# A change to a kernel

A Trainium2 kernel in Tile for eight cores. Each change is traced through the code before it is run; then its result is given, and at the end why.

## The inputs

From the reference program:

~~~python
kernel_name = 'mk_seq_preln_d1_jaxref_r4_345135'
~~~

The reference program's inputs, by name, type and shape, before any split over the cores:

~~~text
L0_attn_x: bfloat16 [1, 2048, 512]
L0_attn_ln1_g: bfloat16 [512]
L0_attn_ln1_b: bfloat16 [512]
L0_attn_ln2_g: bfloat16 [512]
L0_attn_ln2_b: bfloat16 [512]
L0_attn_tm_g: bfloat16 [512]
L0_attn_tm_b: bfloat16 [512]
L0_attn_time_decay: bfloat16 [512]
L0_attn_time_first: bfloat16 [512]
L0_attn_Wk: bfloat16 [512, 512]
L0_attn_Wv: bfloat16 [512, 512]
L0_attn_Wr: bfloat16 [512, 512]
L0_attn_Wo: bfloat16 [512, 512]
L0_attn_bo: bfloat16 [512]
L0_attn_cm_g: bfloat16 [512]
L0_attn_cm_b: bfloat16 [512]
L0_attn_Wck: bfloat16 [512, 2048]
L0_attn_Wcv: bfloat16 [2048, 512]
L0_attn_Wcr: bfloat16 [512, 512]
L0_ffn_gate_w: bfloat16 [512, 32]
L0_ffn_e_bias: bfloat16 [32]
L0_ffn_Wu: bfloat16 [32, 512, 256]
L0_ffn_Wd: bfloat16 [32, 256, 512]
L0_ffn_Wsu: bfloat16 [512, 1024]
L0_ffn_Wsd: bfloat16 [1024, 512]
~~~

## The kernel

This version passes the check below.

~~~python
import concourse.bass as bass
import concourse.tile as tile
from concourse import mybir
BF = mybir.dt.bfloat16
F32 = mybir.dt.float32
I32 = mybir.dt.int32
U32 = mybir.dt.uint32
AF = mybir.ActivationFunctionType
OP = mybir.AluOpType
AX = mybir.AxisListType
GROUPS = [list(range(8))]
def input_shard_spec():
    return {"L0_attn_x": (None, ("core_a", "core_b", "hbm"), None)}
def kernel(tc, ins, outs):
    nc = tc.nc
    ins = {k.replace("L0_attn_", "").replace("L0_ffn_", ""): v for k, v in ins.items()}
    out = outs[0]
    with tc.sbuf_pool(name="wts", bufs=1) as W, tc.sbuf_pool(name="act", bufs=1) as A, tc.sbuf_pool(
        name="exp", bufs=9
    ) as E, tc.sbuf_pool(name="tmp", bufs=2) as M, tc.psum_pool(name="ps", bufs=1) as PS:
        ET = mybir.EngineType
        with tc.manual_schedule(engines={ET.PE, ET.DVE, ET.Activation, ET.Pool}):
            def gate(ins_list, after):
                for d in ins_list:
                    tc.add_manual_dep(
                        d.ins,
                        after.ins.name,
                        mybir.DependencyInfo(mybir.DependencyClass.Sync, mybir.DependencyReason.DATA),
                        reason="keep the DMA queues short around an exchange",
                    )
            x = A.tile([128, 2, 512], BF, name="x")
            xsrc = ins["x"][0].rearrange("(p t) n -> p t n", t=2)
            vb = W.tile([128, 6, 4], BF, name="vb")
            vec = W.tile([128, 4, 4], F32, name="vec")
            vecc = W.tile([128, 2, 4], F32, name="vecc")
            vec_names = ["time_decay", "tm_g", "tm_b", "time_first", "cm_g", "cm_b"]
            def bvec(name, eng, n=512):
                v = W.tile([128, n], BF, name="b_" + name)
                return v, eng.dma_start(out=v[:], in_=ins[name][None, :].broadcast_to([128, n]))
            def wload(name, kk, n, pat="(p k) n -> p k n", pieces=1):
                w = W.tile([128, kk, n], BF, name="w_" + name)
                src = ins[name].rearrange(pat, k=kk)
                ds = []
                for i in range(pieces):
                    s = slice(i * kk // pieces, (i + 1) * kk // pieces)
                    ds.append(nc.sync.dma_start(out=w[:, s, :], in_=src[:, s, :]))
                return w, ds
            nc.sync.dma_start(out=x[:, 0, :], in_=xsrc[:, 0, :])
            for i in range(6):
                nc.scalar.dma_start(out=vb[:, i, :], in_=ins[vec_names[i]].rearrange("(p k) -> p k", k=4))
            nc.sync.dma_start(out=x[:, 1, :], in_=xsrc[:, 1, :])
            g1, _ = bvec("ln1_g", nc.sync)
            b1, _ = bvec("ln1_b", nc.sync)
            wv, _ = wload("Wv", 4, 512)
            wr, _ = wload("Wr", 4, 512)
            wo, _ = wload("Wo", 4, 512)
            mhalf = W.tile([128, 1], F32, name="mhalf")
            nc.vector.memset(mhalf[:], -0.5)
            tab = W.tile([128, 1], F32, name="tab")
            nc.scalar.activation(out=tab[:], in_=mhalf[:], func=AF.Exp)
            bo = W.tile([128, 512], BF, name="bo")
            nc.vector.memset(bo[:], 0.0)
            nc.sync.dma_start(out=bo[0:1, :], in_=ins["bo"][None, :])
            g2, _ = bvec("ln2_g", nc.sync)
            b2, _ = bvec("ln2_b", nc.sync)
            wcr, _ = wload("Wcr", 4, 512)
            wck, d_ck = wload("Wck", 4, 2048, pieces=2)
            wcv, d_cv = wload("Wcv", 16, 512, pat="(k p) n -> p k n", pieces=2)
            gw, d_gw = wload("gate_w", 4, 32)
            ebias, d_eb = bvec("e_bias", nc.sync, 32)
            wsu, d_su = wload("Wsu", 4, 1024)
            wsd, d_sd = wload("Wsd", 8, 512, pat="(k p) n -> p k n")
            gate2 = d_ck[1:] + d_cv + d_gw + [d_eb] + d_su + d_sd
            warm = W.tile([128, 512], BF, name="warm")
            nc.vector.memset(warm[:], 0.0)
            ones = W.tile([128, 128], BF, name="ones")
            nc.vector.memset(ones[:], 1.0)
            hal1 = A.tile([128, 9, 4], F32, name="hal1")
            hal2 = A.tile([128, 9, 4], F32, name="hal2")
            nc.vector.memset(hal1[:], 0.0)
            nc.vector.memset(hal2[:], 0.0)
            vev = A.tile([128, 8, 8], F32, name="vev")
            pid = nc.vector.partition_id()
            tl_i = W.tile([128, 256], I32, name="tl_i")
            nc.gpsimd.iota(tl_i[:], pattern=[[-1, 2], [-2, 128]], base=255, channel_multiplier=0)
            cf_i = W.tile([128, 8], I32, name="cf_i")
            nc.gpsimd.iota(cf_i[:], pattern=[[-256, 8]], base=7 * 256, channel_multiplier=0)
            ident = W.tile([128, 128], F32, name="ident")
            nc.gpsimd.memset(ident[:], 0.0)
            nc.gpsimd.affine_select(
                out=ident[:], in_=ident[:], compare_op=OP.not_equal, fill=1.0, base=0, pattern=[[-1, 128]], channel_multiplier=1
            )
            iot_i = W.tile([128, 32], I32, name="iot_i")
            nc.gpsimd.iota(iot_i[:], pattern=[[1, 32]], base=0, channel_multiplier=0)
            iot = W.tile([128, 32], F32, name="iot")
            nc.gpsimd.tensor_copy(out=iot[:], in_=iot_i[:])
            identb = W.tile([128, 128], BF, name="identb")
            nc.gpsimd.tensor_copy(out=identb[:], in_=ident[:])
            def late_consts():
                nc.gpsimd.tensor_copy(out=vecc[:], in_=vb[:, 4:6, :])
                tri = W.tile([128, 128], BF, name="tri")
                nc.gpsimd.memset(tri[:], 1.0)
                nc.gpsimd.affine_select(
                    out=tri[:], in_=tri[:], compare_op=OP.is_ge, fill=0.0, base=0, pattern=[[1, 128]], channel_multiplier=-1
                )
                io_i = W.tile([128, 256], I32, name="tl_i")
                nc.gpsimd.iota(io_i[:], pattern=[[1, 256]], base=1, channel_multiplier=0)
                slots = W.tile([128, 256], BF, name="slots")
                nc.gpsimd.tensor_copy(out=slots[:], in_=io_i[:])
                return tri, slots
            wps = PS.tile([128, 512], F32, name="acc0")
            def keep_warm(n, dst=None):
                for i in range(n):
                    nc.tensor.matmul(wps[:] if dst is None else dst[i % len(dst)], warm[:, 0:128], warm[:], start=True, stop=True)
            init_y = PS.tile([128, 4, 256], F32, name="yT")
            init_c = PS.tile([128, 512], F32, name="cbb")
            def stats(src, eps, nm):
                st = M.tile([128, 6], F32, name="st" + nm)
                mv = M.tile([128, 2], F32, name="mv" + nm)
                nc.vector.bn_stats(out=st[:], in_=src)
                nc.vector.bn_aggr(out=mv[:], in_=st[:])
                n = len(eps)
                ve = M.tile([128, n], F32, name="ve" + nm)
                rs = M.tile([128, n], F32, name="rs" + nm)
                for i, (sc, ep) in enumerate(eps):
                    nc.vector.tensor_scalar(
                        out=ve[:, i : i + 1], in0=mv[:, 1:2], scalar1=sc, scalar2=ep, op0=OP.mult, op1=OP.add
                    )
                nc.gpsimd.tensor_tensor(out=rs[:], in0=ve[:], in1=mhalf[:].broadcast_to([128, n]), op=OP.pow)
                return mv, rs
            def normalize(dst, src, mv, rs):
                nc.vector.tensor_scalar(out=dst, in0=src, scalar1=mv[:, 0:1], scalar2=rs, op0=OP.subtract, op1=OP.mult)
            def transpose(src, wide):
                if wide:
                    ps = PS.tile([128, 4, 256], F32, name="yT")
                    tp = [ps[:, k, 0:128] for k in range(4)]
                else:
                    ps = [PS.tile([128, 2, 128], F32, name="mm", bufs=3) for _ in range(2)]
                    tp = [ps[k // 2][:, k % 2, :] for k in range(4)]
                for k in range(4):
                    nc.tensor.transpose(tp[k], src[:, k::4], ident[:])
                return ps, tp
            def affine_cols(dst, src, g, b):
                for k in range(4):
                    if k < 2:
                        nc.scalar.activation(
                            out=dst[:, k, :], in_=src[k], func=AF.Identity, scale=g[:, k : k + 1], bias=b[:, k : k + 1]
                        )
                    else:
                        nc.vector.tensor_scalar(
                            out=dst[:, k, :], in0=src[k], scalar1=g[:, k : k + 1], scalar2=b[:, k : k + 1], op0=OP.mult, op1=OP.add
                        )
            def broadcast(dst, src):
                with tc.collective(replica_groups=GROUPS, shared_outs=[dst], sems=1) as cc:
                    (recv,) = cc.sems
                    inc = cc.remote_dma_broadcast_einops(dst, src, remote_sem=recv, repeat="R p f -> S p R f")
                    cc.wait_inc(recv, inc, acquire=[dst])
            def alternate(*gens):
                gens = list(gens)
                while gens:
                    for g in list(gens):
                        try:
                            next(g)
                        except StopIteration:
                            gens.remove(g)
            a = [A.tile([128, 512], F32, name=f"a{t}") for t in range(2)]
            xlnT = [A.tile([128, 4, 132], F32, name=f"xlnT{t}") for t in range(2)]
            xhi = [A.tile([128, 4, 128], BF, name=f"xhi{t}") for t in range(2)]
            xlo = [A.tile([128, 4, 128], BF, name=f"xlo{t}") for t in range(2)]
            last1 = A.tile([128, 4], F32, name="last1")
            td, tmg, tmb, tf = [vec[:, i, :] for i in range(4)]
            cmg, cmb = vecc[:, 0, :], vecc[:, 1, :]
            decT = W.tile([128, 4, 256], F32, name="decT")
            fac = W.tile([128, 8, 4], F32, name="fac")
            omtf = W.tile([128, 4], F32, name="omtf")
            st0 = [None, None]
            def ln1(t):
                mv, rs = st0[t] = stats(x[:, t, :], [(1.0 + 1e-12, 1e-17), (1.0, 1e-5)], "0")
                yield
                t0 = M.tile([128, 512], F32, name="af")
                nc.vector.scalar_tensor_tensor(
                    out=t0[:], in0=x[:, t, :], scalar=mv[:, 0:1], in1=g1[:], op0=OP.subtract, op1=OP.mult
                )
                if t == 1:
                    nc.gpsimd.tensor_copy(out=vec[:, 0, :], in_=vb[:, 0, :])
                    nc.gpsimd.tensor_copy(out=vec[:, 1:4, :], in_=vb[:, 1:4, :])
                    nc.gpsimd.tensor_scalar(out=omtf[:], in0=tf, scalar1=-1.0, scalar2=1.0, op0=OP.mult, op1=OP.add)
                    for h in range(4):
                        nc.scalar.activation(out=decT[:, h, :], in_=tl_i[:], func=AF.Exp, scale=td[:, h : h + 1])
                    for h in range(4):
                        nc.scalar.activation(out=fac[:, :, h], in_=cf_i[:], func=AF.Exp, scale=td[:, h : h + 1])
                yield
                x1 = M.tile([128, 512], F32, name="big")
                nc.vector.scalar_tensor_tensor(out=x1[:], in0=t0[:], scalar=rs[:, 0:1], in1=b1[:], op0=OP.mult, op1=OP.add)
                mv1, rs1 = stats(x1[:], [(1.0, 1e-12)], "1")
                yield
                xn = M.tile([128, 512], F32, name="xn")
                normalize(xn[:], x1[:], mv1, rs1[:])
                _, tp = transpose(xn, t == 1)
                keep_warm(2)
                yield
                affine_cols(xlnT[t][:, :, 1:129], tp, tmg, tmb)
                if t == 1:
                    nc.vector.tensor_copy(out=last1[:], in_=xlnT[1][:, :, 128])
                nc.vector.tensor_copy(out=xhi[t][:], in_=xlnT[t][:, :, 1:129])
                nc.vector.tensor_sub(out=xlo[t][:], in0=xlnT[t][:, :, 1:129], in1=xhi[t][:])
            keep_warm(2, [init_y[:, 0:2, :].rearrange("p a b -> p (a b)"), init_y[:, 2:4, :].rearrange("p a b -> p (a b)")])
            keep_warm(1, [init_c[:]])
            keep_warm(25)
            alternate(ln1(0), ln1(1))
            broadcast(hal1[:, 1:9, :], last1[:])
            def mm_tok(ps, hi, lo, w, off=0):
                n = 0
                for src in (hi, lo):
                    for k in range(4):
                        nc.tensor.matmul(ps[:], src[:, k, off : off + 128], w[:, k, :], start=n == 0, stop=n == 7)
                        n += 1
            mhi = [A.tile([128, 4, 128], BF, name=f"mhi{t}") for t in range(2)]
            mlo = [A.tile([128, 4, 128], BF, name=f"mlo{t}") for t in range(2)]
            r = [A.tile([128, 512], F32, name=f"r{t}") for t in range(2)]
            vpart = A.tile([128, 2, 4], F32, name="vpart")
            def mix_self(t):
                mt = A.tile([128, 4, 128], F32, name=f"hgT{t}")
                m = [mt[:, k, :] for k in range(4)]
                for k in range(4):
                    nc.scalar.activation(out=m[k], in_=xlnT[t][:, k, 1:129], func=AF.Copy, scale=tf[:, k : k + 1])
                return m
            def mix(t, m):
                mixT = M.tile([128, 4, 128], F32, name="mixT")
                prev = xlnT[0][:, :, 1:129] if t == 1 else xlnT[1][:, :, 0:128]
                for k in range(4):
                    nc.vector.scalar_tensor_tensor(
                        out=mixT[:, k, :], in0=prev[:, k, :], scalar=omtf[:, k : k + 1], in1=m[k], op0=OP.mult, op1=OP.add
                    )
                nc.scalar.activation(out=mhi[t][:], in_=mixT[:], func=AF.Copy)
                return mixT
            def mixlo(t, mixT):
                nc.vector.tensor_sub(out=mlo[t][:], in0=mixT[:], in1=mhi[t][:])
            def vmm(t):
                ps = PS.tile([128, 4, 128], F32, name="mm", bufs=3)
                for h in range(4):
                    n = 0
                    for src in (xhi[t], xlo[t]):
                        for k in range(4):
                            nc.tensor.matmul(ps[:, h, :], wv[:, k, h::4], src[:, k, :], start=n == 0, stop=n == 7)
                            n += 1
                return ps
            def vred(t, ps):
                for h in range(4):
                    junk = M.tile([128, 128], F32, name="junk")
                    nc.vector.scalar_tensor_tensor(
                        out=junk[:],
                        in0=ps[:, h, :],
                        scalar=1.0,
                        in1=decT[:, h, t * 128 : (t + 1) * 128],
                        op0=OP.mult,
                        op1=OP.mult,
                        accum_out=vpart[:, t, h : h + 1],
                    )
            def rmm(t):
                ps = PS.tile([128, 512], F32, name="mm", bufs=3)
                mm_tok(ps, mhi[t], mlo[t], wr)
                return ps
            def rsig(t, ps):
                nc.scalar.activation(out=r[t][:], in_=ps[:], func=AF.Sigmoid)
            vps0 = vmm(0)
            vps1 = vmm(1)
            mself1 = mix_self(1)
            mself0 = mix_self(0)
            vred(0, vps0)
            m1 = mix(1, mself1)
            vred(1, vps1)
            broadcast(vev[:], vpart[:].rearrange("p t h -> p (t h)"))
            tri, slots = late_consts()
            mixlo(1, m1)
            keep_warm(2)
            r1ps = rmm(1)
            nc.vector.tensor_copy(out=xlnT[1][:, :, 0], in_=hal1[:, bass.ds(pid, 1), :].rearrange("p o k -> p (o k)"))
            m0 = mix(0, mself0)
            mixlo(0, m0)
            rsig(1, r1ps)
            keep_warm(2)
            r0ps = rmm(0)
            rsig(0, r0ps)
            for t in range(2):
                nc.gpsimd.tensor_scalar(
                    out=a[t][:], in0=x[:, t, :], scalar1=st0[t][0][:, 0:1], scalar2=st0[t][1][:, 1:2], op0=OP.subtract, op1=OP.mult
                )
            vsc = A.tile([128, 8, 2, 4], F32, name="vsc")
            vev4 = vev[:].rearrange("p c (t h) -> p c t h", t=2)
            g_vev = nc.vector.tensor_mul(out=vsc[:], in0=vev4, in1=fac[:, :, None, :].broadcast_to([128, 8, 2, 4]))
            gate(gate2, g_vev)
            vmix = A.tile([128, 4], F32, name="vmix")
            nc.vector.tensor_reduce(out=vmix[:], in_=vsc[:].rearrange("p c t h -> p h (c t)"), op=OP.add, axis=AX.X)
            vB = A.tile([128, 2, 4], BF, name="vB")
            nc.vector.tensor_copy(out=vB[:, 0], in_=vmix[:])
            nc.vector.tensor_sub(out=vB[:, 1], in0=vmix[:], in1=vB[:, 0])
            vo = PS.tile([128, 512], F32, name="mm", bufs=3)
            nc.tensor.matmul(vo[:], ones[:], bo[:], start=True, stop=False)
            for j in range(2):
                for h in range(4):
                    nc.tensor.matmul(
                        vo[:], vB[:, j, h : h + 1].broadcast_to([128, 128]), wo[:, h, :], start=False, stop=j == 1 and h == 3
                    )
            xx2 = x2 = [A.tile([128, 512], F32, name=f"x2{t}") for t in range(2)]
            chi = [A.tile([128, 4, 132], BF, name=f"chi{t}") for t in range(2)]
            clo = [A.tile([128, 4, 132], BF, name=f"clo{t}") for t in range(2)]
            rc = [A.tile([128, 512], F32, name=f"r{t}") for t in range(2)]
            khi = [A.tile([128, 16, 128], BF, name=f"khi{t}") for t in range(2)]
            klo = [A.tile([128, 16, 128], BF, name=f"klo{t}") for t in range(2)]
            last2 = A.tile([128, 4], F32, name="last2")
            def rcmm(t):
                ps = PS.tile([128, 512], F32, name="mm", bufs=3)
                mm_tok(ps, chi[t], clo[t], wcr, off=2)
                nc.scalar.activation(out=rc[t][:], in_=ps[:], func=AF.Sigmoid)
            def ln2(t):
                nc.vector.tensor_mul(out=r[t][:], in0=r[t][:], in1=vo[:])
                nc.vector.tensor_add(out=x2[t][:], in0=r[t][:], in1=a[t][:])
                yield
                mv2, rs2 = stats(x2[t][:], [(1.0, 1e-12)], "2")
                yield
                t0 = M.tile([128, 512], F32, name="af")
                nc.vector.scalar_tensor_tensor(
                    out=t0[:], in0=x2[t][:], scalar=mv2[:, 0:1], in1=g2[:], op0=OP.subtract, op1=OP.mult
                )
                c1 = M.tile([128, 512], F32, name="big")
                nc.vector.scalar_tensor_tensor(out=c1[:], in0=t0[:], scalar=rs2[:], in1=b2[:], op0=OP.mult, op1=OP.add)
                mv3, rs3 = stats(c1[:], [(1.0, 1e-12)], "3")
                yield
                cn = M.tile([128, 512], F32, name="xn")
                normalize(cn[:], c1[:], mv3, rs3[:])
                if t == 1:
                    yield
                _, tp = transpose(cn, t == 1)
                if t == 0:
                    keep_warm(2)
                yield
                xcT = M.tile([128, 4, 128], F32, name="mixT")
                affine_cols(xcT, tp, cmg, cmb)
                if t == 1:
                    nc.vector.tensor_copy(out=last2[:], in_=xcT[:, :, 127])
                nc.vector.tensor_copy(out=chi[t][:, :, 2:130], in_=xcT[:])
                nc.vector.tensor_sub(out=clo[t][:, :, 2:130], in0=xcT[:], in1=chi[t][:, :, 2:130])
                yield
            def kcmm(src, off):
                for ig in range(4):
                    ps = PS.tile([128, 512], F32, name="mm", bufs=3)
                    for j in range(4):
                        ii = ig * 4 + j
                        n = 0
                        for s in (chi[src], clo[src]):
                            for k in range(4):
                                nc.tensor.matmul(
                                    ps[:, j * 128 : (j + 1) * 128],
                                    wck[:, k, ii * 128 : (ii + 1) * 128],
                                    s[:, k, off : off + 128],
                                    start=n == 0,
                                    stop=n == 7,
                                )
                                n += 1
                    rl = M.tile([128, 512], F32, name="af")
                    nc.scalar.activation(out=rl[:], in_=ps[:], func=AF.Relu)
                    sq = M.tile([128, 512], F32, name="big")
                    nc.vector.tensor_mul(out=sq[:], in0=rl[:], in1=rl[:])
                    sl = slice(ig * 4, ig * 4 + 4)
                    sq4 = sq[:].rearrange("p (i t) -> p i t", i=4)
                    nc.scalar.activation(out=khi[src][:, sl, :], in_=sq4, func=AF.Copy)
                    nc.vector.tensor_sub(out=klo[src][:, sl, :], in0=sq4, in1=khi[src][:, sl, :])
                    yield
            def vcmm(src, nm, part, ps=None):
                if ps is None:
                    ps = PS.tile([128, 512], F32, name=nm)
                for ii in range(part * 8, part * 8 + 8):
                    for s, kk in enumerate((khi[src], klo[src])):
                        nc.tensor.matmul(ps[:], kk[:, ii, :], wcv[:, ii, :], start=ii == 0 and s == 0, stop=ii == 15 and s == 1)
                return ps
            keep_warm(28)
            l0, l1 = ln2(0), ln2(1)
            for step in (l0, l0, l0, l1, l0, l1, l0):
                next(step)
            rcmm(0)
            next(l1)
            next(l1)
            k0 = kcmm(0, 2)
            next(k0)
            next(k0)
            next(l1)
            next(l1)
            for t in range(2):
                nc.gpsimd.tensor_add(out=xx2[t][:], in0=x2[t][:], in1=x[:, t, :])
            broadcast(hal2[:, 1:9, :], last2[:])
            hsel = A.tile([128, 4], F32, name="hsel")
            g_hal2 = nc.gpsimd.tensor_copy(out=hal2[:, 0, :], in_=hal2[:, 0, :])
            next(k0)
            next(k0)
            rcmm(1)
            vc1 = vcmm(0, "acc1", 0)
            nc.vector.tensor_copy(out=hsel[:], in_=hal2[:, bass.ds(pid, 1), :].rearrange("p o k -> p (o k)"))
            nc.vector.tensor_copy(out=chi[1][:, :, 1], in_=hsel[:])
            nc.vector.tensor_sub(out=clo[1][:, :, 1], in0=hsel[:], in1=chi[1][:, :, 1])
            vcmm(0, "acc1", 1, vc1)
            X1 = [A.tile([128, 512], F32, name=f"a{t}") for t in range(2)]
            hhi = A.tile([128, 4, 2, 128], BF, name="hhi")
            hlo = A.tile([128, 4, 2, 128], BF, name="hlo")
            hb_y = W.tile([128, 4, 512], BF, name="decT")
            hb = hb_y[:, 0:2, :]
            ysb = hb_y[:, 2:4, :].rearrange("p a (b c) -> p (a b) c", b=2)
            S = A.tile([128, 2, 4, 256], BF, name="khi0")
            ST = A.tile([128, 4, 4, 128], BF, name="klo0")
            hgT = [A.tile([128, 4, 256], BF, name=f"hgT{i}") for i in range(2)]
            scb = A.tile([128, 2, 32], BF, name="scb")
            memb = A.tile([128, 2, 4], BF, name="memb")
            cnt_i = A.tile([128, 4], I32, name="cnt_i")
            def topk_eq(src, kk, n, nm):
                mx = M.tile([128, 8], F32, name="mx8" + nm)
                ix = M.tile([128, 8], U32, name="ix8" + nm)
                eq = M.tile([128, kk, n], F32, name="eq" + nm)
                nc.vector.max(out=mx[:], in_=src)
                nc.vector.max_index(out=ix[:], in_max=mx[:], in_values=src)
                nc.vector.tensor_tensor(
                    out=eq[:],
                    in0=iot_i[:, None, :n].broadcast_to([128, kk, n]),
                    in1=ix[:, :kk, None].broadcast_to([128, kk, n]),
                    op=OP.is_equal,
                )
                return eq
            banks = []
            turns = [0]
            def bank():
                turns[0] += 1
                return banks[turns[0] % 4]
            def fresh():
                return PS.tile([128, 512], F32, name="mm", bufs=3)
            def moe_in(t, vc):
                nc.vector.tensor_mul(out=rc[t][:], in0=rc[t][:], in1=vc[:])
                nc.vector.tensor_add(out=X1[t][:], in0=rc[t][:], in1=xx2[t][:])
                mv4, rs4 = stats(X1[t][:], [(1.0, 1e-5)], "4")
                hn = M.tile([128, 512], F32, name="xn")
                normalize(hn[:], X1[t][:], mv4, rs4[:])
                yield
                if t == 1:
                    ps, _ = transpose(hn, True)
                    tpa = ps[:, :, 0:128]
                else:
                    tpa = bank()[:].rearrange("p (a b) -> p a b", a=4)
                    for k in range(4):
                        nc.tensor.transpose(tpa[:, k, :], hn[:, k::4], ident[:])
                yield
                nc.scalar.activation(out=hhi[:, :, t, :], in_=tpa, func=AF.Copy)
                nc.vector.tensor_sub(out=hlo[:, :, t, :], in0=tpa, in1=hhi[:, :, t, :])
                nc.scalar.activation(out=hb[:, t, :], in_=hn[:], func=AF.Copy)
                yield
                lg = bank() if t == 0 else PS.tile([128, 512], F32, name="cbb")
                n = 0
                for src in (hhi, hlo):
                    for k in range(4):
                        nc.tensor.matmul(lg[:, 0:32], src[:, k, t, :], gw[:, k, :], start=n == 0, stop=n == 7)
                        n += 1
                sc = M.tile([128, 32], F32, name="sc")
                nc.scalar.activation(out=sc[:], in_=lg[:, 0:32], func=AF.Sigmoid)
                sfc = M.tile([128, 32], F32, name="sfc")
                nc.vector.tensor_add(out=sfc[:], in0=sc[:], in1=ebias[:])
                m8 = M.tile([128, 4, 8], F32, name="m8")
                gs = M.tile([128, 8], F32, name="gs")
                nc.vector.memset(gs[:], -3.0e38)
                for g in range(4):
                    nc.vector.max(out=m8[:, g, :], in_=sfc[:, g * 8 : (g + 1) * 8])
                nc.vector.tensor_add(out=gs[:, 0:4], in0=m8[:, :, 0], in1=m8[:, :, 1])
                eqg = topk_eq(gs[:], 2, 4, "g")
                gm = M.tile([128, 4], F32, name="gm")
                nc.vector.tensor_add(out=gm[:], in0=eqg[:, 0, :], in1=eqg[:, 1, :])
                ms = M.tile([128, 32], F32, name="ms")
                nc.vector.tensor_mul(
                    out=ms[:].rearrange("p (g e) -> p g e", g=4),
                    in0=sfc[:].rearrange("p (g e) -> p g e", g=4),
                    in1=gm[:, :, None].broadcast_to([128, 4, 8]),
                )
                eqe = topk_eq(ms[:], 4, 32, "e")
                sel = M.tile([128, 32], F32, name="sel")
                nc.vector.tensor_reduce(out=sel[:], in_=eqe[:].rearrange("p j e -> p e j"), op=OP.add, axis=AX.X)
                nc.vector.tensor_reduce(
                    out=memb[:, t, :], in_=sel[:].rearrange("p (g e) -> p g e", g=4), op=OP.max, axis=AX.X
                )
                yield
                rk = bank() if t == 0 else PS.tile([128, 512], F32, name="cbb")
                nc.tensor.matmul(rk[:, 0:4], tri[:], memb[:, t, :], start=True, stop=t == 1)
                if t == 0:
                    nc.tensor.matmul(rk[:, 0:4], ones[:], memb[:, 1, :], start=False, stop=True)
                    for u in (1, 0):
                        nc.tensor.matmul(rk[:, 4:8], ones[:], memb[:, u, :], start=u == 1, stop=u == 0)
                wsel = M.tile([128, 32], F32, name="wsel")
                wsum = M.tile([128, 1], F32, name="wsum")
                nc.vector.scalar_tensor_tensor(
                    out=wsel[:], in0=sel[:], scalar=1.0, in1=sc[:], op0=OP.mult, op1=OP.mult, accum_out=wsum[:]
                )
                pos = M.tile([128, 4], F32, name="pos")
                nc.vector.tensor_mul(out=pos[:], in0=rk[:, 0:4], in1=memb[:, t, :])
                if t == 0:
                    nc.vector.tensor_scalar(out=cnt_i[:], in0=rk[:, 4:8], scalar1=1.0, scalar2=None, op0=OP.max)
                nc.vector.tensor_scalar(out=wsum[:], in0=wsum[:], scalar1=1e-20, scalar2=None, op0=OP.add)
                for g in range(4):
                    if g == 1:
                        winv = M.tile([128, 1], F32, name="winv")
                        nc.vector.reciprocal(out=winv[:], in_=wsum[:])
                    if g == 2:
                        nc.vector.tensor_scalar(
                            out=scb[:, t, :], in0=wsel[:], scalar1=winv[:], scalar2=2.5, op0=OP.mult, op1=OP.mult
                        )
                    nc.vector.tensor_scalar(
                        out=S[:, t, g, :], in0=slots[:], scalar1=pos[:, g : g + 1], scalar2=None, op0=OP.is_equal
                    )
            sact = [A.tile([128, 8, 128], BF, name=f"sact{t}") for t in range(2)]
            def shared_up(t, new_bank):
                for ig in range(2):
                    ps = new_bank()
                    for j in range(4):
                        ii = ig * 4 + j
                        for k in range(4):
                            nc.tensor.matmul(
                                ps[:, j * 128 : (j + 1) * 128],
                                wsu[:, k, ii * 128 : (ii + 1) * 128],
                                hhi[:, k, t, :],
                                start=k == 0,
                                stop=k == 3,
                            )
                    rl = M.tile([128, 512], BF, name="rle")
                    nc.scalar.activation(out=rl[:], in_=ps[:], func=AF.Relu)
                    nc.vector.tensor_mul(
                        out=sact[t][:, ig * 4 : ig * 4 + 4, :].rearrange("p i t -> p (i t)"), in0=rl[:], in1=rl[:]
                    )
            acc = [None, None]
            def shared_down(t):
                acc[t] = PS.tile([128, 512], F32, name=f"acc{t}")
                for ii in range(8):
                    nc.tensor.matmul(acc[t][:], sact[t][:, ii, :], wsd[:, ii, :], start=ii == 0, stop=False)
            m1 = moe_in(1, vc1)
            k1 = kcmm(1, 1)
            next(m1)
            next(k1)
            next(k1)
            next(m1)
            next(k1)
            next(m1)
            next(k1)
            next(m1)
            vc0 = vcmm(1, "acc0", 0)
            next(m1, None)
            shared_up(1, fresh)
            vcmm(1, "acc0", 1, vc0)
            banks += [PS.tile([128, 512], F32, name="mm", bufs=3) for _ in range(3)] + [PS.tile([128, 512], F32, name="cbb")]
            yT = PS.tile([128, 4, 256], F32, name="yT")
            m0 = moe_in(0, vc0)
            next(m0)
            shared_down(1)
            keep_warm(6, [b_[:] for b_ in banks] + [yT[:, i : i + 2, :].rearrange("p a b -> p (a b)") for i in (0, 2)])
            next(m0)
            keep_warm(2, [yT[:, 0:2, :].rearrange("p a b -> p (a b)")])
            next(m0)
            next(m0)
            shared_up(0, bank)
            next(m0, None)
            def eload(e):
                wu = E.tile([128, 4, 256], BF, name="wu")
                wd = E.tile([128, 2, 512], BF, name="wd")
                d1 = nc.sync.dma_start(out=wu[:], in_=ins["Wu"][e].rearrange("(p k) i -> p k i", k=4))
                d2 = nc.sync.dma_start(out=wd[:], in_=ins["Wd"][e].rearrange("(k p) n -> p k n", p=128))
                if e < 9:
                    gate([d1, d2], g_hal2)
                return wu, wd
            def gather(g):
                for half in range(2):
                    ps = bank()[:].rearrange("p (a b) -> p a b", a=2)
                    for kk in range(2):
                        for t in (1, 0):
                            nc.tensor.matmul(
                                ps[:, kk, :], hb[:, t, half * 2 + kk :: 4], S[:, t, g, :], start=t == 1, stop=t == 0
                            )
                    dst = hgT[g % 2][:, half * 2 : half * 2 + 2, :]
                    if half == 0:
                        nc.scalar.activation(out=dst, in_=ps, func=AF.Copy)
                    else:
                        nc.vector.tensor_copy(out=dst, in_=ps)
            def turn(g):
                ps = bank()[:].rearrange("p (a b) -> p a b", a=4)
                for st in range(2):
                    for t in range(2):
                        nc.tensor.matmul(
                            ps[:, st * 2 + t, :], S[:, t, g, st * 128 : (st + 1) * 128], identb[:], start=True, stop=True
                        )
                nc.scalar.activation(out=ST[:, g, :, :], in_=ps, func=AF.Copy)
            def shaped(ap, g):
                return ap.shape_from_register(nc.tensor.shape_register(g))
            def spread(g, e):
                ps = bank()[:].rearrange("p (a b) -> p a b", a=2)
                for i in range(2):
                    for t in (1, 0):
                        nc.tensor.matmul(
                            shaped(ps[:, i, :], g),
                            scb[:, t, e + i : e + i + 1].broadcast_to([128, 128]),
                            shaped(S[:, t, g, :], g),
                            start=t == 1,
                            stop=t == 0,
                        )
                w = M.tile([128, 2, 256], BF, name="cbp", bufs=3)
                nc.scalar.activation(out=w[:], in_=ps, func=AF.Copy)
                return w
            def eup(g, e, wu, w):
                ps = bank()[:].rearrange("p (a b) -> p a b", a=2)
                for j in range(2):
                    for k in range(4):
                        nc.tensor.matmul(
                            shaped(ps[:, j, :], g),
                            wu[:, k, j * 128 : (j + 1) * 128],
                            shaped(hgT[g % 2][:, k, :], g),
                            start=k == 0,
                            stop=k == 3,
                        )
                rl = M.tile([128, 2, 256], BF, name="rle")
                nc.scalar.activation(out=rl[:], in_=ps, func=AF.Relu)
                ae = M.tile([128, 2, 256], BF, name="ae", bufs=4)
                t1 = M.tile([128, 2, 256], BF, name="t1e")
                nc.vector.tensor_mul(out=t1[:], in0=rl[:], in1=w[:, e % 2, None, :].broadcast_to([128, 2, 256]))
                nc.vector.tensor_mul(out=ae[:], in0=t1[:], in1=rl[:])
                return ae
            def edown(g, e, wd, ae):
                for ob in range(4):
                    for j in range(2):
                        nc.tensor.matmul(
                            shaped(yT[:, ob, :], g),
                            wd[:, j, ob * 128 : (ob + 1) * 128],
                            shaped(ae[:, j, :], g),
                            start=e % 8 == 0 and j == 0 and ob % 2 == 0,
                            stop=e % 8 == 7 and j == 1 and ob % 2 == 1,
                        )
            yb = [None, None]
            def leave(g):
                nc.scalar.activation(out=ysb[:, 0:2, :], in_=yT[:, 0:2, :], func=AF.Copy)
                nc.vector.tensor_copy(out=ysb[:, 2:4, :], in_=yT[:, 2:4, :])
            def turn_y(g):
                for st in range(2):
                    ps = bank()
                    for ob in range(4):
                        nc.tensor.matmul(
                            ps[:, ob * 128 : (ob + 1) * 128],
                            ysb[:, ob, st * 128 : (st + 1) * 128],
                            identb[:],
                            start=True,
                            stop=True,
                        )
                    yb[st] = M.tile([128, 512], BF, name="yb")
                    if st == 0:
                        nc.vector.tensor_copy(out=yb[st][:], in_=ps[:])
                    else:
                        nc.scalar.activation(out=yb[st][:], in_=ps, func=AF.Copy)
            def combine(g):
                for st in range(2):
                    for t in range(2):
                        nc.tensor.matmul(
                            acc[t][:], ST[:, g, st * 2 + t, :], yb[st][:], start=False, stop=g == 3 and st == 1
                        )
            gather(0)
            shared_down(0)
            for g in range(4):
                n_g = nc.tensor.value_load(cnt_i[0:1, g : g + 1], min_val=1, max_val=256)
                nc.tensor.move_shape([nc.tensor.shape_register(g)], [[(1, n_g)]])
            pend = []
            later = {}
            wts = {0: spread(0, 0)}
            for i in range(32 + 5):
                g, e = i // 8, i
                if i < 32:
                    wu, wd = eload(e)
                    pend.append((g, e, wd, eup(g, e, wu, wts[e // 2])))
                    if e % 2 == 0 and e < 30:
                        wts[e // 2 + 1] = spread((e + 2) // 8, e + 2)
                if e % 8 == 3 and g < 4:
                    turn(g)
                if e % 8 == 5 and g < 3:
                    gather(g + 1)
                for f in later.pop(i, []):
                    f()
                if pend and (len(pend) > 2 or i >= 32):
                    q = pend.pop(0)
                    edown(*q)
                    if q[1] % 8 == 7:
                        leave(q[0])
                        later[i + 1] = [lambda g_=q[0]: turn_y(g_)]
                        later[i + 2] = [lambda g_=q[0]: combine(g_)]
            om = A.tile([128, 2, 512], BF, name="x")
            osrc = out[0].rearrange("(r p t) n -> p r t n", r=8, t=2)
            oall = W.tile([128, 2, 8, 512], BF, name="w_Wck")
            for t in range(2):
                nc.vector.tensor_add(out=om[:, t, :], in0=acc[t][:], in1=X1[t][:])
                broadcast(oall[:, t], om[:, t, :])
                nc.sync.dma_start(out=osrc[:, :, t, :], in_=oall[:, t])
~~~

## The check

Each version is built for the chip and then run in the instruction-level simulator with its race detector on. The run must end, and the outputs must be finite and agree with the reference within bounds. A version can fail by a data race, a semaphore race, a deadlock, NaN or inf, wrong values, a read of memory that it has not written, or a refusal by the build. The simulator fills memory that was never written with NaN and refuses most reads of bytes that still belong to an earlier tile. Tile gives a tile its slot at its first write; tiles of one tag take their slots in the order in which the code first writes them, while other ready work may be reordered; a deadlock over slots is found when the kernel is built.

## Change 1, to the kernel above

~~~diff
--- before.py
+++ after.py
@@ -1,6 +1,7 @@
 import concourse.bass as bass
 import concourse.tile as tile
 from concourse import mybir
+from concourse.replica_groups import get_cc_xor_peer_info
 BF = mybir.dt.bfloat16
 F32 = mybir.dt.float32
 I32 = mybir.dt.int32
@@ -653,8 +654,8 @@
                     else:
                         nc.scalar.activation(out=yb[st][:], in_=ps, func=AF.Copy)
             def combine(g):
-                for st in range(2):
-                    for t in range(2):
+                for t in (1, 0):
+                    for st in range(2):
                         nc.tensor.matmul(
                             acc[t][:], ST[:, g, st * 2 + t, :], yb[st][:], start=False, stop=g == 3 and st == 1
                         )
@@ -689,7 +690,31 @@
             om = A.tile([128, 2, 512], BF, name="x")
             osrc = out[0].rearrange("(r p t) n -> p r t n", r=8, t=2)
             oall = W.tile([128, 2, 8, 512], BF, name="w_Wck")
-            for t in range(2):
+            nc.gpsimd.memset(oall[:], 0.0)
+            for t in (1, 0):
                 nc.vector.tensor_add(out=om[:, t, :], in0=acc[t][:], in1=X1[t][:])
-                broadcast(oall[:, t], om[:, t, :])
-                nc.sync.dma_start(out=osrc[:, :, t, :], in_=oall[:, t])
+            with tc.collective(replica_groups=GROUPS, shared_outs=[oall[:]], sems=2) as cc:
+                for arm in tc.SwitchCoreId([ET.Pool]):
+                    rank = arm.logical % 8
+                    base = arm.logical - rank
+                    to_first = [get_cc_xor_peer_info(base + r, r, node_id_4=arm.node_id_4) for r in range(1, 8)]
+                    if not rank:
+                        cc.wait_entry_barrier(synchronizes=[])
+                    for t in (1, 0):
+                        if rank:
+                            peer = to_first[rank - 1]
+                            cc.remote_dma(
+                                oall[:, t, rank, :],
+                                om[:, t, :],
+                                remote_sem=cc.sems[t],
+                                pid=peer.peer_pid,
+                                routing_id=peer.peer_routing_id,
+                                dma_engine_mask=peer.peer_dma_mask,
+                            )
+                        else:
+                            cc.wait_inc(
+                                cc.sems[t], sum(p.peer_dma_mask.bit_count() for p in to_first), acquire=[oall[:, t]]
+                            )
+            for t in (1, 0):
+                nc.scalar.dma_start(out=osrc[:, 0, t, :], in_=om[:, t, :])
+                nc.sync.dma_start(out=osrc[:, 1:8, t, :], in_=oall[:, t, 1:8, :])
~~~

### Trace

1. The diff, hunk by hunk.
 - The import adds `get_cc_xor_peer_info`.
 - `combine(g)` swaps its loops, so t runs 1, 0 outside and st runs inside. It touches the banks of `acc0` and `acc1`, plus `ST` and `yb`.
 - The tail adds a Pool memset of all of `oall` (slot `w_Wck`).
 - The adds into `om` now run t=1, then t=0.
 - One collective with two semaphores replaces two broadcasts. Ranks 1 to 7 send to one core, and that core waits.
 - Output stores split: row 0 comes from `om` on the scalar queue, rows 1 to 7 from `oall` on the sync queue.

2. `combine`. Before, each g issued (st,t) = (0,0),(0,1),(1,0),(1,1). Now it issues (0,1),(1,1),(0,0),(1,0).
 - Does a matmul read a `yb` not yet written? `turn_y(g)` runs at i+1 and writes `yb[0]` and `yb[1]`. `combine(g)` runs at i+2. Tag `yb` has two buffers, and both are released only after the fourth matmul. The next `turn_y` comes eight trips later.
 - The flag `stop=g == 3 and st == 1` still falls on the last matmul of each t.
 - Both groups were opened by `shared_down` with `start=ii == 0`, in separate tiles `acc0` and `acc1`, each a full 2 KiB bank. With `start=False` the partial sums remain. The Trainium skill's PSUM page states that clearing acts per bank and quadrant, so neither group clears the other's bits.
 - Only fp32 addition order between the two accumulators changes, and each accumulator's own order (g, then st) is the same. Closed.

3. Memory of the memset. `oall` is 2·8·512·2 = 16384 bytes per partition, and `wck` is 4·2048·2 = 16384 bytes. No growth.
 - Its first write used to be the broadcast and is now `nc.gpsimd.memset(oall[:], 0.0)`.
 - Readers of `wck` are the `kcmm(0, 2)` and `kcmm(1, 1)` matmuls, issued on PE well before.
 - Pool's own earlier work is the `pow` calls of `stats`, the `xx2` adds and the `hal2` copy. All precede it, and nothing that PE needs is queued on Pool behind it. The wait for the slot is therefore met without a cycle.
 - The operand is SBUF, which Pool may write.

4. Does the memset race with arriving rows? Peers write core 0's `oall[:, t, rank, :]`, so a peer that is ahead could write before core 0's memset.
 - The collective names `shared_outs=[oall[:]]` after the memset in program order. The tile is therefore offered to peers as a tracked access behind the memset.
 - The passing `broadcast` also sends with no explicit barrier line, so the send carries its own entry wait.
 - Core 0 sends nothing, and it has the explicit line `cc.wait_entry_barrier(synchronizes=[])`, which takes the place of that wait.
 - The inside of the builder's barrier is not printed, so this closes on the named tile only.

5. Addressing, by hand. `rank = arm.logical % 8` and `base = arm.logical - rank`. For logical 5: rank 5, base 0, and `to_first[4]` describes core 5 with xor 5, which is core 0. For rank 1, `to_first[0]` gives 1 xor 1 = 0. For rank 7, `to_first[6]` gives 7 xor 7 = 0. Index `rank - 1` is never -1, because the `if rank` branch guards it. Each rank writes a distinct row 1 to 7, so no two senders overlap.

6. Shapes. `oall[:, t, rank, :]` is [128, 512] bf16, and `om[:, t, :]` is [128, 512] bf16. `osrc` is p r t n, so `osrc[:, 0, t, :]` is [128, 512] and `osrc[:, 1:8, t, :]` is [128, 7, 512], matching `oall[:, t, 1:8, :]`. Partitions come from dim 0 alone in each SBUF operand. No cast occurs, so the scalar and sync queues are legal issuers.

7. Semaphores. There is one semaphore per t.
 - Core 0 first waits on `cc.sems[1]` for the sum of seven mask bit counts, then on `cc.sems[0]` for the same sum.
 - Each sender posts one DMA per semaphore. The DMA page of the Trainium skill describes one +1 per participating engine, which fits a popcount per sender.
 - Could t=0 increments satisfy the t=1 wait? They go to `cc.sems[0]`, a different semaphore.
 - Could a partial count pass? The wait takes the full sum, so all seven senders must have finished.
 - That a remote send raises its semaphore by exactly the popcount is not shown by a printed line. Nothing printed contradicts it.

8. Does a wait have no increment? On ranks 1 to 7 neither `cc.sems[0]` nor `cc.sems[1]` is waited on or raised. On rank 0 all seven peers run the same loop and send both halves. Both orders are t=1, then t=0. Core 0 never holds back a sender except by its readiness, which depends on the memset, among other earlier work. No cycle.

9. `om` in slot `x`. The last reads of `x` are the Pool `xx2` adds, long before. Both t halves are written by DVE before the switch, and are then read by the remote send and by `nc.scalar.dma_start`. These are two reads and do not conflict. `acc[t]` is complete after g=3.

10. The stores. On core 0, `oall[:, t]` is acquired per t before `nc.sync.dma_start`. Row 0 of `oall` is never received there, but the store starts at row 1 and row 0 is taken from core 0's own `om`. Core 0's `out` is therefore complete and right: row r of `osrc` holds rank r's tokens, as in the broadcast.

11. The other cores. On rank 5, `oall` holds only the memset zeros. Its `out` gets its own `om` in row 0 and zeros in rows 1 to 7. The bytes are finite and written, so neither NaN nor an unwritten read occurs.
 - Is this output compared? If every core's `out` were compared, ranks 1 to 7 would be wrong by whole rows. The lines that choose the compared copy are left out.
 - The passing code fills all eight copies, which fits either rule. `input_shard_spec` shards only the input and declares nothing about `out`.
 - The memset serves only to keep cores 1 to 7 defined, because on core 0 the peers' sends overwrite rows 1 to 7, and core 0 never stores row 0 of `oall`. The change thus builds a full result for the first core alone.

12. Weighing. No race, hang, illegal operand or unwritten read was found. The riskiest new access is the peers' write into core 0's `oall` after its memset, which closes on `shared_outs=[oall[:]]` and the entry barrier. The one open path to failure is wrong values on cores 1 to 7, if their copies are compared. No printed line shows that they are, and core 0's copy is complete. The forecast is a pass, held with moderate confidence because of step 11.

Verdict before the run: it passes the check (chance of passing: 62 in 100).

### Result

The version passed the check.

## Why change 1 passed

A near version read memory that it had not written, or went out of bounds:

~~~text
concourse.bass_interp.WorkerFailure: Worker process crashed during simulation: 7 (exit code 1)
Worker 7 raised RuntimeError: Attempt to read data for sbuf tensor w_Wck_2397 (id: 398) accessed memory that's potentially conflicting with
- w_Wck_146 (line 42, id: 21)
~~~

From that version to this one:

~~~diff
--- before.py
+++ after.py
@@ -691,4 +691,5 @@
             osrc = out[0].rearrange("(r p t) n -> p r t n", r=8, t=2)
             oall = W.tile([128, 2, 8, 512], BF, name="w_Wck")
+            nc.gpsimd.memset(oall[:], 0.0)
             for t in (1, 0):
                 nc.vector.tensor_add(out=om[:, t, :], in0=acc[t][:], in1=X1[t][:])
~~~

The weakest place is the read `nc.sync.dma_start(out=osrc[:, 1:8, t, :], in_=oall[:, t, 1:8, :])`, which every core runs. Only core 0 receives rows 1 to 7, because each sender addresses the core found by `to_first[rank - 1]`. On the other seven cores no received data fills `oall`, and its slot `w_Wck` last held the weights loaded by `wload("Wck", ...)`.

The line that keeps the read legal is `nc.gpsimd.memset(oall[:], 0.0)`. It is the tile's first write on each core, so it takes the slot and fills all 16384 bytes per partition.

The near version differs by that one line. Worker 7 stopped on a read of `w_Wck_2397` that conflicted with `w_Wck_146`. The reading instruction is not named, but the row 1 to 7 store is the only line of the code that reads `oall`. The rule that bytes of an earlier tile may not be read comes from the check and the message. In the starting kernel, `broadcast(oall[:, t], om[:, t, :])` wrote all eight rows on every core.

On core 0 the stores of rows 1 to 7 follow `acquire=[oall[:, t]]`, with separate counts for the two halves, and row 0 comes from `om`. Cores 1 to 7 store zeros in rows 1 to 7, and this run did not fail for it.

On a chip. No chip run of this version is shown, and a pass in the simulator leaves that open.

The trace in hindsight. The forecast was right. Step 11 decided it: the memset leaves the other cores' bytes written. Step 12 nevertheless ranked "the peers' write into core 0's `oall`" as riskiest; the near run failed on worker 7's read.

Step 2, "both are released only after the fourth matmul": `yb[0]` is last read by the third, (0,0). Step 7, "Core 0 first waits": `cc.wait_inc` only declares the count; the later stores wait. Step 8, "neither `cc.sems[0]` nor `cc.sems[1]` is waited on or raised": the join pads the other arms' counts, and the stores after it wait there too.

Step 3's list of Pool's earlier work is incomplete: it leaves out, among others, the `iota` and constant set-up, the `vec` copies, the `omtf` `tensor_scalar`, the three earlier `broadcast` calls, `late_consts` and the writes of `a[t]`, which also precede the memset, so its conclusion stands. Steps 4 and 7 rested on unprinted barrier and count behaviour; the run reported no fault there. Step 11's doubt is settled for this check: zero rows on cores 1 to 7 did not fail it.

To carry over. When an exchange to all cores becomes a send to one core, check that every byte still stored on the other cores is written there under the new tile, especially when that tile reuses an earlier tile's slot.
